# Softmax denominators in the second attention: reciprocal moved onto the Vector engine, with the Activation copy and the GpSimd power removed

A Trainium2 kernel in raw Bass, reviewed for correctness before it was run.

## The reference

~~~python
import numpy as np
import jax
import jax.numpy as jnp
def _softmax(x, axis=-1):
    return jax.nn.softmax(x, axis=axis)
def _gelu(x):
    return jax.nn.gelu(x, approximate=True)
def _silu(x):
    return jax.nn.silu(x)
def _sigmoid(x):
    return jax.nn.sigmoid(x)
def _layernorm(x, axis=-1, eps=1e-05):
    m = jnp.mean(x, axis=axis, keepdims=True)
    v = jnp.var(x, axis=axis, keepdims=True)
    return (x - m) / jnp.sqrt(v + eps)
def _scatter_add(tgt, idx, src, axis=0):
    return tgt.at[idx].add(src)
def _segment_sum(src, seg, n):
    return jax.ops.segment_sum(src, seg, n)
kernel_name = 'mk_xattn_ffn_d2_seqx_r4_cfa015'
def setup_inputs(seed: int=0):
    np.random.seed(seed)
    _w = jnp.asarray
    def _rec_inputs():
        import jax
        import jax.numpy as jnp
        _rk = jax.random.key(seed)
        x = -0.0002928 + 1 * jax.random.normal(jax.random.fold_in(_rk, 1), (4, 512, 256), jnp.float32)
        _lenS = 512 - jax.random.randint(jax.random.fold_in(_rk, 7), (4,), 0, max(1, 512 // 4) + 1, jnp.int32)
        _lenS2 = 512 - jax.random.randint(jax.random.fold_in(_rk, 8), (4,), 0, max(1, 512 // 4) + 1, jnp.int32)
        _ctx_1024P = jax.random.normal(jax.random.fold_in(_rk, 11), (4, 16, 256), jnp.float32)
        _ctx_1024c = jax.random.dirichlet(jax.random.fold_in(_rk, 511), 0.3 * jnp.ones((16,), jnp.float32), (4, 512))
        _ctx_1024t = jnp.einsum('bsk,bkd->bsd', _ctx_1024c, _ctx_1024P)
        _ctx_1024t = _ctx_1024t * jax.lax.rsqrt(jnp.mean(jnp.square(_ctx_1024t)) + 1e-12) * 0.953939
        ctx_1024 = -1.39393e-06 + 0.999914 * (_ctx_1024t + 0.3 * jax.random.normal(jax.random.fold_in(_rk, 611), (4, 512, 256), jnp.float32))
        _validS = jnp.arange(512)[None, :] < _lenS[:, None]
        _validS2 = jnp.arange(512)[None, :] < _lenS2[:, None]
        _causal = jnp.tril(jnp.ones((512, 512), dtype=bool))
        mask_SxS2_bk1 = jnp.broadcast_to(_validS2[0:1, :], (512, 512))
        return (x, ctx_1024, mask_SxS2_bk1)
    x, ctx_1024, mask_SxS2_bk1 = _rec_inputs()
    def _L0_xattn_setup():
        import jax, jax.numpy as jnp
        import numpy as np
        D_MODEL = 256
        NHEAD = 16
        HEAD_DIM = D_MODEL // NHEAD
        B, SQ, SK = (2, 512, 512)
        key = jax.random.key(seed)
        ks = jax.random.split(key, 12)
        s = 0.02
        inp = {'q': jax.random.normal(ks[0], (B, SQ, D_MODEL), jnp.float32), 'k': jax.random.normal(ks[1], (B, SK, D_MODEL), jnp.float32), 'v': jax.random.normal(ks[2], (B, SK, D_MODEL), jnp.float32), 'causal_mask': jnp.triu(jnp.ones((SQ, SK), jnp.bool_), k=1), 'Wq': jax.random.normal(ks[3], (D_MODEL, D_MODEL), jnp.float32) * s, 'bq': jnp.zeros((D_MODEL,), jnp.float32), 'Wk': jax.random.normal(ks[4], (D_MODEL, D_MODEL), jnp.float32) * s, 'bk': jnp.zeros((D_MODEL,), jnp.float32), 'Wv': jax.random.normal(ks[5], (D_MODEL, D_MODEL), jnp.float32) * s, 'bv': jnp.zeros((D_MODEL,), jnp.float32), 'Wo': jax.random.normal(ks[6], (D_MODEL, D_MODEL), jnp.float32) * s, 'bo': jnp.zeros((D_MODEL,), jnp.float32)}
        return inp
    _L0_xattn_all = _L0_xattn_setup()
    _L0_xattn_in = {k: v for k, v in _L0_xattn_all.items() if k in ('Wq', 'bq', 'Wk', 'bk', 'Wv', 'bv', 'Wo', 'bo')}
    del _L0_xattn_all
    def _L0_ffn_setup():
        import jax, jax.numpy as jnp
        import numpy as np
        B, S, D, F, E = (4, 512, 256, 1024, 8)
        key = jax.random.key(seed)
        ks = jax.random.split(key, 7)
        s1 = 1.0 / np.sqrt(D)
        s2 = 1.0 / np.sqrt(F)
        x = jax.random.normal(ks[0], (B, S, D), dtype=jnp.float32)
        W1 = jax.random.uniform(ks[1], (E, D, F), jnp.float32, -s1, s1)
        b1 = jax.random.uniform(ks[2], (E, F), jnp.float32, -s1, s1)
        W2 = jax.random.uniform(ks[3], (E, F, D), jnp.float32, -s2, s2)
        b2 = jax.random.uniform(ks[4], (E, D), jnp.float32, -s2, s2)
        Wr = jax.random.uniform(ks[5], (D, E), jnp.float32, -s1, s1)
        br = jax.random.uniform(ks[6], (E,), jnp.float32, -s1, s1)
        return {'x': x, 'W1': W1, 'b1': b1, 'W2': W2, 'b2': b2, 'Wr': Wr, 'br': br}
    _L0_ffn_all = _L0_ffn_setup()
    _L0_ffn_in = {k: v for k, v in _L0_ffn_all.items() if k in ('W1', 'b1', 'W2', 'b2', 'Wr', 'br')}
    del _L0_ffn_all
    def _L1_xattn_setup():
        import jax, jax.numpy as jnp
        import numpy as np
        H, DK, DV = (16, 64, 64)
        MEM = 128
        D_MODEL = 256
        OUT_DIM = 256
        key = jax.random.key(seed)
        ks = jax.random.split(key, 12)
        B, S = (2, 512)
        scale = 1.0 / np.sqrt(D_MODEL)
        inp = {'queries': jax.random.normal(ks[0], (B, S, D_MODEL), jnp.float32), 'keys': jax.random.normal(ks[1], (B, S, D_MODEL), jnp.float32), 'values': jax.random.normal(ks[2], (B, S, D_MODEL), jnp.float32), 'wq_w': jax.random.normal(ks[3], (D_MODEL, H * DK), jnp.float32) * scale, 'wq_b': jnp.zeros((H * DK,), jnp.float32), 'wk_w': jax.random.normal(ks[4], (D_MODEL, H * DK), jnp.float32) * scale, 'wk_b': jnp.zeros((H * DK,), jnp.float32), 'wv_w': jax.random.normal(ks[5], (D_MODEL, H * DV), jnp.float32) * scale, 'wv_b': jnp.zeros((H * DV,), jnp.float32), 'mk': jax.random.normal(ks[6], (1, MEM, H * DK), jnp.float32) * (0.1 / DK), 'mv': jax.random.normal(ks[7], (1, MEM, H * DV), jnp.float32) * (0.1 / MEM), 'wo_w': jax.random.normal(ks[8], (H * DV, OUT_DIM), jnp.float32) * (1.0 / np.sqrt(H * DV)), 'wo_b': jnp.zeros((OUT_DIM,), jnp.float32)}
        return inp
    _L1_xattn_all = _L1_xattn_setup()
    _L1_xattn_in = {k: v for k, v in _L1_xattn_all.items() if k in ('wq_w', 'wq_b', 'wk_w', 'wk_b', 'wv_w', 'wv_b', 'mk', 'mv', 'wo_w', 'wo_b')}
    del _L1_xattn_all
    def _L1_ffn_setup():
        import jax, jax.numpy as jnp
        import numpy as np
        GROUP = 16
        EPS = 1e-05
        def _dequant(q, scale):
            w = q.astype(jnp.float32) / 7.5 - 1.0
            return w * jnp.repeat(scale, GROUP, axis=1)
        def _qlora_linear(x, q, scale, bias, la, lb):
            w = _dequant(q, scale)
            base = jnp.einsum('btd,od->bto', x, w) + bias
            lora = jnp.einsum('btr,or->bto', jnp.einsum('btd,rd->btr', x, la), lb)
            return base + lora
        def _layernorm(x, g, b):
            mu = jnp.mean(x, axis=-1, keepdims=True)
            var = jnp.mean(jnp.square(x - mu), axis=-1, keepdims=True)
            return (x - mu) * jax.lax.rsqrt(var + EPS) * g + b
        key = jax.random.key(seed)
        ks = jax.random.split(key, 6)
        D, R, B, T = (256, 32, 8, 1024)
        x = jax.random.normal(ks[0], (B, T, D), dtype=jnp.float32)
        qweights = jax.random.randint(ks[1], (6, D, D), 0, 16, dtype=jnp.int32)
        scales = jax.random.uniform(ks[2], (6, D, D // GROUP), dtype=jnp.float32)
        biases = jax.random.normal(ks[3], (6, D), dtype=jnp.float32) * 0.02
        lora_a = jax.random.normal(ks[4], (6, R, D), dtype=jnp.float32) * 0.02
        lora_b = jax.random.normal(ks[5], (6, D, R), dtype=jnp.float32) * 0.02
        ln_gamma = jnp.ones((3, D), dtype=jnp.float32)
        ln_beta = jnp.zeros((3, D), dtype=jnp.float32)
        return {'x': x, 'qweights': qweights, 'scales': scales, 'biases': biases, 'lora_a': lora_a, 'lora_b': lora_b, 'ln_gamma': ln_gamma, 'ln_beta': ln_beta}
    _L1_ffn_all = _L1_ffn_setup()
    _L1_ffn_in = {k: v for k, v in _L1_ffn_all.items() if k in ('qweights', 'scales', 'biases', 'lora_a', 'lora_b', 'ln_gamma', 'ln_beta')}
    del _L1_ffn_all
    return {'x': x, 'ctx_1024': ctx_1024, 'mask_SxS2_bk1': mask_SxS2_bk1, 'L0_xattn_Wq': _L0_xattn_in['Wq'], 'L0_xattn_bq': _L0_xattn_in['bq'], 'L0_xattn_Wk': _L0_xattn_in['Wk'], 'L0_xattn_bk': _L0_xattn_in['bk'], 'L0_xattn_Wv': _L0_xattn_in['Wv'], 'L0_xattn_bv': _L0_xattn_in['bv'], 'L0_xattn_Wo': _L0_xattn_in['Wo'], 'L0_xattn_bo': _L0_xattn_in['bo'], 'L0_ffn_W1': _L0_ffn_in['W1'], 'L0_ffn_b1': _L0_ffn_in['b1'], 'L0_ffn_W2': _L0_ffn_in['W2'], 'L0_ffn_b2': _L0_ffn_in['b2'], 'L0_ffn_Wr': _L0_ffn_in['Wr'], 'L0_ffn_br': _L0_ffn_in['br'], 'L1_xattn_wq_w': _L1_xattn_in['wq_w'], 'L1_xattn_wq_b': _L1_xattn_in['wq_b'], 'L1_xattn_wk_w': _L1_xattn_in['wk_w'], 'L1_xattn_wk_b': _L1_xattn_in['wk_b'], 'L1_xattn_wv_w': _L1_xattn_in['wv_w'], 'L1_xattn_wv_b': _L1_xattn_in['wv_b'], 'L1_xattn_mk': _L1_xattn_in['mk'], 'L1_xattn_mv': _L1_xattn_in['mv'], 'L1_xattn_wo_w': _L1_xattn_in['wo_w'], 'L1_xattn_wo_b': _L1_xattn_in['wo_b'], 'L1_ffn_qweights': _L1_ffn_in['qweights'], 'L1_ffn_scales': _L1_ffn_in['scales'], 'L1_ffn_biases': _L1_ffn_in['biases'], 'L1_ffn_lora_a': _L1_ffn_in['lora_a'], 'L1_ffn_lora_b': _L1_ffn_in['lora_b'], 'L1_ffn_ln_gamma': _L1_ffn_in['ln_gamma'], 'L1_ffn_ln_beta': _L1_ffn_in['ln_beta']}
def reference(x, ctx_1024, mask_SxS2_bk1, L0_xattn_Wq, L0_xattn_bq, L0_xattn_Wk, L0_xattn_bk, L0_xattn_Wv, L0_xattn_bv, L0_xattn_Wo, L0_xattn_bo, L0_ffn_W1, L0_ffn_b1, L0_ffn_W2, L0_ffn_b2, L0_ffn_Wr, L0_ffn_br, L1_xattn_wq_w, L1_xattn_wq_b, L1_xattn_wk_w, L1_xattn_wk_b, L1_xattn_wv_w, L1_xattn_wv_b, L1_xattn_mk, L1_xattn_mv, L1_xattn_wo_w, L1_xattn_wo_b, L1_ffn_qweights, L1_ffn_scales, L1_ffn_biases, L1_ffn_lora_a, L1_ffn_lora_b, L1_ffn_ln_gamma, L1_ffn_ln_beta):
    import jax
    import jax.numpy as jnp
    def _L0_xattn_ref(q, k, v, causal_mask, Wq, bq, Wk, bk, Wv, bv, Wo, bo):
        import jax, jax.numpy as jnp
        import numpy as np
        D_MODEL = 256
        NHEAD = 16
        HEAD_DIM = D_MODEL // NHEAD
        B, SQ, SK = (2, 512, 512)
        Bq, Sq, D = q.shape
        Sk = k.shape[1]
        H, Dh = (NHEAD, HEAD_DIM)
        scale = Dh ** (-0.5)
        qh = (q @ Wq.T + bq).reshape(Bq, Sq, H, Dh).transpose(0, 2, 1, 3)
        kh = (k @ Wk.T + bk).reshape(Bq, Sk, H, Dh).transpose(0, 2, 1, 3)
        vh = (v @ Wv.T + bv).reshape(Bq, Sk, H, Dh).transpose(0, 2, 1, 3)
        attn = jnp.einsum('bhqd,bhkd->bhqk', qh, kh) * scale
        attn = jnp.where(causal_mask[None, None, :, :], -jnp.inf, attn)
        attn = jax.nn.softmax(attn, axis=-1)
        out = jnp.einsum('bhqk,bhkd->bhqd', attn, vh)
        out = out.transpose(0, 2, 1, 3).reshape(Bq, Sq, D)
        return out @ Wo.T + bo
    def _L0_ffn_ref(x, W1, b1, W2, b2, Wr, br):
        import jax, jax.numpy as jnp
        import numpy as np
        B, S, D, F, E = (4, 512, 256, 1024, 8)
        b, s, d = x.shape
        e = Wr.shape[1]
        logits = x @ Wr + br
        idx = jnp.argmax(logits, axis=-1)
        probs = jax.nn.softmax(logits, axis=-1)
        gates = jnp.take_along_axis(probs, idx[..., None], axis=-1)[..., 0]
        xf = x.reshape(-1, d)
        idxf = idx.reshape(-1)
        gf = gates.reshape(-1)
        out = jnp.zeros_like(xf)
        for ei in range(e):
            h = jax.nn.gelu(xf @ W1[ei] + b1[ei], approximate=False)
            y = h @ W2[ei] + b2[ei]
            mask = (idxf == ei).astype(xf.dtype)
            out = out + y * (gf * mask)[:, None]
        return out.reshape(b, s, d)
    def _L1_xattn_ref(queries, keys, values, wq_w, wq_b, wk_w, wk_b, wv_w, wv_b, mk, mv, wo_w, wo_b):
        import jax, jax.numpy as jnp
        import numpy as np
        H, DK, DV = (16, 64, 64)
        MEM = 128
        D_MODEL = 256
        OUT_DIM = 256
        B, S, _ = queries.shape
        q = (queries @ wq_w + wq_b).reshape(B, S, H, DK).transpose(0, 2, 1, 3)
        k_proj = keys @ wk_w + wk_b
        v_proj = values @ wv_w + wv_b
        k_ext = jnp.concatenate([k_proj, jnp.broadcast_to(mk, (B, MEM, H * DK))], axis=1)
        v_ext = jnp.concatenate([v_proj, jnp.broadcast_to(mv, (B, MEM, H * DV))], axis=1)
        T = S + MEM
        k = k_ext.reshape(B, T, H, DK).transpose(0, 2, 1, 3)
        v = v_ext.reshape(B, T, H, DV).transpose(0, 2, 1, 3)
        scores = jnp.einsum('bhsd,bhtd->bhst', q, k) / jnp.sqrt(jnp.float32(DK))
        attn = jax.nn.softmax(scores, axis=-1)
        out = jnp.einsum('bhst,bhtd->bhsd', attn, v)
        out = out.transpose(0, 2, 1, 3).reshape(B, S, H * DV)
        return out @ wo_w + wo_b
    def _L1_ffn_ref(x, qweights, scales, biases, lora_a, lora_b, ln_gamma, ln_beta):
        import jax, jax.numpy as jnp
        import numpy as np
        GROUP = 16
        EPS = 1e-05
        def _dequant(q, scale):
            w = q.astype(jnp.float32) / 7.5 - 1.0
            return w * jnp.repeat(scale, GROUP, axis=1)
        def _qlora_linear(x, q, scale, bias, la, lb):
            w = _dequant(q, scale)
            base = jnp.einsum('btd,od->bto', x, w) + bias
            lora = jnp.einsum('btr,or->bto', jnp.einsum('btd,rd->btr', x, la), lb)
            return base + lora
        def _layernorm(x, g, b):
            mu = jnp.mean(x, axis=-1, keepdims=True)
            var = jnp.mean(jnp.square(x - mu), axis=-1, keepdims=True)
            return (x - mu) * jax.lax.rsqrt(var + EPS) * g + b
        h = x
        for blk in range(3):
            i0, i1 = (2 * blk, 2 * blk + 1)
            y = _qlora_linear(h, qweights[i0], scales[i0], biases[i0], lora_a[i0], lora_b[i0])
            y = _layernorm(y, ln_gamma[blk], ln_beta[blk])
            y = jax.nn.gelu(y, approximate=False)
            y = _qlora_linear(y, qweights[i1], scales[i1], biases[i1], lora_a[i1], lora_b[i1])
            h = y + h
        return h
    x = x + _L0_xattn_ref(_layernorm(x, axis=-1), ctx_1024, ctx_1024, mask_SxS2_bk1, L0_xattn_Wq, L0_xattn_bq, L0_xattn_Wk, L0_xattn_bk, L0_xattn_Wv, L0_xattn_bv, L0_xattn_Wo, L0_xattn_bo)
    x = x + _L0_ffn_ref(_layernorm(x, axis=-1), L0_ffn_W1, L0_ffn_b1, L0_ffn_W2, L0_ffn_b2, L0_ffn_Wr, L0_ffn_br)
    x = x + _L1_xattn_ref(_layernorm(x, axis=-1), ctx_1024, ctx_1024, L1_xattn_wq_w, L1_xattn_wq_b, L1_xattn_wk_w, L1_xattn_wk_b, L1_xattn_wv_w, L1_xattn_wv_b, L1_xattn_mk, L1_xattn_mv, L1_xattn_wo_w, L1_xattn_wo_b)
    x = x + _L1_ffn_ref(_layernorm(x, axis=-1), L1_ffn_qweights, L1_ffn_scales, L1_ffn_biases, L1_ffn_lora_a, L1_ffn_lora_b, L1_ffn_ln_gamma, L1_ffn_ln_beta)
    return x
_drawn_inputs = setup_inputs
def setup_inputs(seed=0):
    import zlib
    import numpy as np
    out = dict(_drawn_inputs(seed))
    spreads = {'L0_xattn_bq': (0.0, 0.8),
     'L0_xattn_bk': (0.0, 0.8),
     'L0_xattn_bv': (0.0, 0.1),
     'L0_xattn_bo': (0.0, 0.1),
     'L1_xattn_wq_b': (0.0, 0.448),
     'L1_xattn_wk_b': (0.0, 0.8),
     'L1_xattn_wv_b': (0.0, 0.1),
     'L1_xattn_wo_b': (0.0, 0.1),
     'L1_ffn_ln_gamma': (1.0, 0.2),
     'L1_ffn_ln_beta': (0.0, 0.1)}
    factors = {'L0_xattn_Wq': 8.0,
     'L0_xattn_Wk': 8.0,
     'L0_ffn_b1': 8.0,
     'L0_ffn_b2': 8.0,
     'L0_ffn_br': 4.438,
     'L1_xattn_mk': 8.0,
     'L1_xattn_mv': 8.0,
     'L1_ffn_biases': 7.918,
     'L1_ffn_lora_a': 4.787,
     'L1_ffn_lora_b': 4.796}
    for name, (base, spread) in spreads.items():
        noise = np.random.default_rng([zlib.crc32(name.encode()), seed]).standard_normal(out[name].shape)
        drawn = base * np.exp(spread * noise) if base else spread * noise
        out[name] = jnp.asarray(drawn.astype(out[name].dtype))
    for name, factor in factors.items():
        out[name] = (out[name] * factor).astype(out[name].dtype)
    return out
~~~

## The kernel before

This version passed the check below.

Parts that the change does not touch are left out, as marked.

~~~python
from contextlib import ExitStack
import concourse.bass as bass
from concourse import mybir
F32 = mybir.dt.float32
F32R = mybir.dt.float32r
BF16 = mybir.dt.bfloat16
I32 = mybir.dt.int32
U32 = mybir.dt.uint32
U8 = mybir.dt.uint8
ALU = mybir.AluOpType
ACT = mybir.ActivationFunctionType
AX = mybir.AxisListType.X
P = 128
B, S, D = 4, 512, 256
NT = S // P
DC = D // P
N_TILES = B * NT
EPS = 1e-5
H0, DH0 = 16, 16
SLOT = 32
G0 = P // SLOT
NG0 = H0 // G0
ROWS0 = 3 * DH0 + 1
MASKED = 2.0 ** 120
H1, DK = 16, 64
MEM = P
PAIRS = H1 // 2
KT1 = NT + 1
NLIN, LR, GROUP = 6, 32, 16
E, FF = 8, 1024
FC = FF // P
CT = 256
TT = CT // P
TILES = B * S // CT + E - 1
RING = 3
assert TILES % RING == 0
class Count:
    def __init__(self, sem, per, before=0):
        self.sem, self.per, self.before = sem, per, before
    def at(self, b, n):
        assert isinstance(b, int) or self.before + n > 0
        return b * self.per + (self.before + n)
    def wait(self, eng, b, n):
        at = self.at(b, n)
        if not isinstance(at, int) or at > 0:
            eng.wait_ge(self.sem, at)
    def wait_apart(self, eng, b, n, met, at):
        value = self.at(b, n)
        if not isinstance(value, int):
            value = eng.to_reg(value)
        eng.wait_ge(met, at)
        eng.wait_ge(self.sem, value)
def attention0(nc, x_all, A):
    with ExitStack() as ctx:
        def sb(name, shape, dt=F32):
            return ctx.enter_context(nc.sbuf_tensor("a0_" + name, shape, dt))
        def ps(name, shape, dt=F32):
            return ctx.enter_context(nc.psum_tensor("a0_" + name, shape, dt))
        def sem(name):
            return ctx.enter_context(nc.semaphore("a0_" + name))
# ... lines 61 to 97 left out
        M_USES = NT + 4 + NT + H0 * NT + NG0 + NG0 + NT
# ... lines 99 to 120 left out
        N_LOADS = 8 + B
# ... lines 122 to 145 left out
        def _(pool):
# ... lines 147 to 158 left out
            with pool.Fori(0, B) as b:
                stats_done.wait(pool, b, 3)
                pool.tensor_tensor(rstd[:], rstd[:], minus_half[:], ALU.pow).then_inc(rstd_ready.sem, 1)
        @block.scalar
        def _(act):
# ... lines 164 to 172 left out
        def _(dve):
# ... lines 174 to 184 left out
            with dve.Fori(0, B) as b:
# ... lines 186 to 233 left out
                def turn_maxima(g):
# ... lines 235 to 240 left out
                    dve.engine_nop().then_inc(m_free.sem, 1)
                def normalize(g):
                    m = filled()
                    dve.reciprocal(recip[:], m).then_inc(recip_ready.sem, 1)
                    recip_ready.wait(dve, b, g + 1)
                    dve.tensor_tensor(o_norm[:, g, :], o_raw[:], recip[:], ALU.mult).then_inc(m_free.sem, 1)
                for i in range(0, G0 * NT, 3):
                    maxima(i)
# ... lines 249 to 271 left out
        def _(pe):
# ... lines 273 to 275 left out
            with pe.Fori(0, B) as b:
# ... lines 277 to 322 left out
                def scores(g, j):
# ... lines 324 to 334 left out
                    mm.then_inc(s_full.sem, 1)
                def times_v(g, kt):
                    exp_done.wait(pe, b, 8 * g + 2 * kt + 2)
                    if kt == 0 and g:
# ... lines 339 to 371 left out
def route(nc, x_all, xn_all, slot, gate, owner, A):
    with ExitStack() as ctx:
        def sb(name, shape, dt=F32):
            return ctx.enter_context(nc.sbuf_tensor("r_" + name, shape, dt))
        def ps(name, shape, dt=F32):
            return ctx.enter_context(nc.psum_tensor("r_" + name, shape, dt))
        def sem(name):
            return ctx.enter_context(nc.semaphore("r_" + name))
# ... lines 380 to 437 left out
        def _(pool):
# ... lines 439 to 454 left out
            with pool.Fori(0, B) as b:
                stats_done.wait(pool, b, 3)
                pool.tensor_tensor(rstd[:], rstd[:], minus_half[:], ALU.pow).then_inc(rstd_ready.sem, 1)
                xn_ready.wait(pool, b, 1)
                pool.tensor_copy(xn_all[:, bass.ds(b * NT, NT), :], xn[:]).then_inc(kept.sem, 1)
# ... lines 460 to 471 left out
        def _(dve):
            dve.wait_ge(loaded, 32)
            with dve.Fori(0, B) as b:
# ... lines 475 to 494 left out
                dve.tensor_tensor(logits[:, bass.ds(b * NT, NT), :], p_l[:],
                                  br[:].unsqueeze(1).broadcast_to([P, NT, E]), ALU.add).then_inc(l_read.sem, 1)
                kept.wait(dve, b, 1)
            dve.wait_ge(l_read.sem, B)
# ... lines 499 to 516 left out
            dve.wait_ge(ranked, 1)
            p_sum_v = p_sum[:].rearrange("p (t e) -> p t e", e=E)
            step(dve.memset(prior[:, 0, :], 0.0))
            for t in range(1, N_TILES):
                step(dve.tensor_tensor(prior[:, t, :], p_sum_v[:, t - 1, :], prior[:, t - 1, :], ALU.add))
            step(dve.tensor_tensor(count[:], p_sum_v[:, N_TILES - 1, :], prior[:, N_TILES - 1, :], ALU.add))
            step(dve.tensor_tensor(over[:], count[:].unsqueeze(2).broadcast_to([P, E, B * S // CT]), steps_of[:],
                                   ALU.is_gt))
            step(dve.tensor_reduce(tiles[:], over[:], AX, ALU.add))
# ... lines 526 to 528 left out
            step(dve.tensor_tensor(end[:], start[:], tiles[:], ALU.add))
            step(dve.tensor_tensor(past[:], tile_id[:], end[:].unsqueeze(1).broadcast_to([P, TILES, E]), ALU.is_ge))
            step(dve.tensor_reduce(owner_f[:], past[:], AX, ALU.add))
            dve.tensor_scalar(owner[:], owner_f[:], float(E - 1), None, ALU.min)
            step(dve.tensor_scalar(start[:], start[:], float(CT), None, ALU.mult))
            step(dve.tensor_tensor(prior[:], prior[:], start[:].unsqueeze(1).broadcast_to([P, N_TILES, E]), ALU.add))
            step(dve.tensor_tensor(prior[:], p_rank[:].rearrange("p (t e) -> p t e", e=E), prior[:], ALU.add))
            step(dve.tensor_tensor(prior[:], prior[:], one_hot[:], ALU.mult))
# ... lines 537 to 539 left out
        def _(pe):
# ... lines 541 to 559 left out
            pe.matmul(p_rank[:], before[:], hot, start=True, stop=True)
            pe.matmul(p_sum[:], ones[:], hot, start=True, stop=True).then_inc(ranked, 1)
def experts(nc, x_all, slot, gate, owner, A):
    with ExitStack() as ctx:
        def sb(name, shape, dt=F32):
            return ctx.enter_context(nc.sbuf_tensor("e_" + name, shape, dt))
        def ps(name, shape, dt=F32):
            return ctx.enter_context(nc.psum_tensor("e_" + name, shape, dt))
        def sem(name):
            return ctx.enter_context(nc.semaphore("e_" + name))
# ... lines 570 to 594 left out
        TURNS = TILES // RING
# ... lines 596 to 646 left out
        def _(dve):
            with dve.Fori(0, TURNS) as i:
                for r in range(RING):
# ... lines 650 to 652 left out
                    if r:
                        y_stored.wait(dve, i, 16 * r)
                    dve.tensor_tensor(y[:, r, :, :], p_y[:, :, 0:D], b2[:, r, :].unsqueeze(1).broadcast_to([P, TT, D]),
                                      ALU.add).then_inc(y_ready.sem, 1)
            dve.wait_ge(gathered, 16 * N_TILES)
# ... lines 658 to 662 left out
        def _(pe):
            pe.wait_ge(consts, 1)
            with pe.Fori(0, TURNS) as i:
                for r in range(RING):
# ... lines 667 to 673 left out
                    for c in range(FC + 2):
# ... lines 675 to 682 left out
                        if c >= 2:
                            d = c - 2
                            h_ready.wait(pe, i, FC * r + d + 1)
                            if d == 0 and r:
                                y_ready.wait(pe, i, r)
                            for t in range(TT):
# ... lines 689 to 692 left out
def mixture(nc, x_all, A):
    with nc.sbuf_tensor("slot", [P, N_TILES], U32) as slot, nc.sbuf_tensor("gate", [P, N_TILES], F32) as gate, \
         nc.sbuf_tensor("owner", [P, TILES], I32) as owner:
        with nc.sbuf_tensor("xn_all", [P, N_TILES, D], F32) as xn_all:
            route(nc, x_all, xn_all, slot, gate, owner, A)
        experts(nc, x_all, slot, gate, owner, A)
def attention1(nc, x_all, A):
    with ExitStack() as ctx:
        def sb(name, shape, dt=F32):
            return ctx.enter_context(nc.sbuf_tensor("a1_" + name, shape, dt))
        def ps(name, shape, dt=F32):
            return ctx.enter_context(nc.psum_tensor("a1_" + name, shape, dt))
        def sem(name):
            return ctx.enter_context(nc.semaphore("a1_" + name))
        HD = H1 * DK
        ROWS = DK + 1
        HELD = 4
        assert PAIRS % HELD == 0
        wq, wk, wv = sb("wq", [P, DC, HD]), sb("wk", [P, DC, HD]), sb("wv", [P, DC, HD])
        wo = sb("wo", [P, PAIRS, D])
        bv = sb("bv", [P, HD])
        bo = sb("bo", [P, D])
        bqk = sb("bqk", [P, 2, PAIRS])
        ident = sb("ident", [P, P])
        ones = sb("ones", [P, DK])
        ctx_t = sb("ctx_t", [P, DC, S])
        xn_t = sb("xn_t", [P, DC, S])
        stats = sb("stats", [P, NT, 6])
        mean_var = sb("mean_var", [P, NT, 2])
        rstd = sb("rstd", [P, NT])
        minus_half = sb("minus_half", [P, NT])
        minus_one = sb("minus_one", [P, 1])
        full = sb("full", [P, 2, S])
        hi = sb("hi", [P, 2, S], F32R)
        lo = sb("lo", [P, 2, S], F32R)
        q_hh = sb("q_hh", [P, 2 * HELD, S], F32R)
        k_hl = sb("k_hl", [P, 2 * HELD, S], F32R)
        q_lm = sb("q_lm", [ROWS, 2 * HELD, S], F32R)
        k_h1 = sb("k_h1", [ROWS, 2 * HELD, S], F32R)
        mem_hl = sb("mem_hl", [P, H1, MEM], F32R)
        mem_h1 = sb("mem_h1", [ROWS, H1, MEM], F32R)
        v = sb("v", [P, 2, NT, 2 * P])
        mem_v = sb("mem_v", [P, HD])
        probs = sb("probs", [P, KT1, 2, S])
        max_ctx = sb("max_ctx", [P, 2 * NT])
        max_mem = sb("max_mem", [P, 2 * NT])
        mx = sb("mx", [P, 2 * NT])
        neg_max = sb("neg_max", [2 * NT, P], F32R)
        recip = sb("recip", [P, S])
        o_norm = sb("o_norm", [P, PAIRS, S])
        xn = o_norm[:, PAIRS - 2:PAIRS, :].rearrange("p a (t d) -> p (a t) d", d=D)
        p_s = ps("p_s", [P, 2, 2, S])
        p_m = ps("p_m", [P, 2, S])
        p_o = ps("p_o", [P, S])
        p_sum = ps("p_sum", [P, S])
        STEPS = (("query", "maximum", "score", "maximum", "score", "maximum", "times_v"),
                 ("key", "maximum", "score", "maximum", "score", "times_v"),
                 ("maximum", "score", "maximum", "score", "maximum", "times_v", "totals"),
                 ("maximum", "score", "maximum", "score", "times_v", "value"),
                 ("turn", "score", "score", "times_v", "value", "total", "rows"))
        PER_MAX = 2 * (NT + 1)
        def steps(p, kt, ahead):
            for what in STEPS[kt]:
                if what == "value" and (p % 2 == 0 or p == PAIRS - 1):
                    continue
                if what == "rows" and (p != PAIRS - 3 or not ahead):
                    continue
                if not ahead and (what in ("query", "key") and p + 2 >= PAIRS
                                  or what in ("maximum", "turn") and p + 1 >= PAIRS):
                    continue
                yield what
        FILLS = {"query": 1, "key": 1, "maximum": 1, "turn": 1, "value": 1, "rows": NT}
        DVE_FILLS = {"maximum": 1, "value": 1, "rows": NT}
        def fills(kinds, last_p=PAIRS - 1, last=None):
            return sum(kinds.get(w, 0) for p in range(last_p + 1) for kt in range(KT1) for w in steps(p, kt, True))
        BEFORE = NT + 4 + 2 + PER_MAX + 1
        DVE_BEFORE = NT + 2 + PER_MAX
        PER = fills(FILLS) + 2 + NT
# ... lines 771 to 776 left out
        xn_ready = Count(sem("xn_ready"), 1)
        biased = Count(sem("biased"), 1)
        m_full = Count(sem("m_full"), PER, BEFORE)
        m_free = Count(sem("m_free"), fills(DVE_FILLS) + 2 + NT, DVE_BEFORE)
        hi_ready = Count(sem("hi_ready"), 2 * PAIRS)
        full_ready = Count(sem("full_ready"), 2 * PAIRS)
        split_ready = Count(sem("split_ready"), 2 * PAIRS)
        stacked = Count(sem("stacked"), 16 * 12 * PAIRS)
        mx_ready = Count(sem("mx_ready"), PAIRS)
        nm_ready = Count(sem("nm_ready"), PAIRS)
        nm_in = Count(sem("nm_in"), 16 * PAIRS)
        s_full = Count(sem("s_full"), KT1 * PAIRS)
        exp_done = Count(sem("exp_done"), KT1 * PAIRS)
        pv_done = Count(sem("pv_done"), KT1 * PAIRS)
        two_added = Count(sem("two_added"), 2 * PAIRS)
        summed = Count(sem("summed"), 3 * PAIRS)
        o_read = Count(sem("o_read"), PAIRS)
        sum_read = Count(sem("sum_read"), PAIRS)
        recip_ready = Count(sem("recip_ready"), PAIRS)
        norm_ready = Count(sem("norm_ready"), PAIRS)
        added = Count(sem("added"), NT)
        block = ctx.enter_context(nc.Block())
        class Fill:
            def __init__(self, start=0):
                self.n = start
            def bank(self):
                self.n += 1
                return p_m[:, (BEFORE + self.n - 1) % 2, :]
        @block.sync
        def _(sp):
            for dst, src in ((xn_t[:].rearrange("p c n -> p (c n)"), A["L1_mk"]), (bqk[:], A["L1_bqk"]),
                             (wq[:], A["L1_wq"]), (wk[:], A["L1_wk"]), (wv[:], A["L1_wv"]), (wo[:], A["L1_wo"]),
                             (bv[:], A["L1_bv"].partition_broadcast(P)), (bo[:], A["L1_bo"].partition_broadcast(P)),
                             (mem_v[:], A["L1_mv"])):
                sp.dma_start(dst, src).then_inc(loaded, 16)
            sp.wait_ge(prep, 3)
            for i in range(2):
# ... lines 814 to 833 left out
            def turn(b, ahead):
                for p in range(PAIRS):
                    if ahead or p + 2 < PAIRS:
                        stack(b, p + 2)
                    if ahead or p + 1 < PAIRS:
                        bring_maxima(b, p + 1)
                    if p == PAIRS - 3 and ahead:
                        m_full.wait(sp, b, fills(FILLS, p))
                        sp.dma_start(ctx_t[:], A["ctx_t"][b + 1]).then_inc(ctx_in.sem, 16)
            sp.dma_start(ctx_t[:], A["ctx_t"][0]).then_inc(ctx_in.sem, 16)
            stack(-1, PAIRS)
            stack(-1, PAIRS + 1)
            bring_maxima(-1, PAIRS)
            with sp.Fori(0, B - 1) as b:
                turn(b, True)
            turn(B - 1, False)
        @block.gpsimd
        def _(pool):
            pool.memset(ident[:], 0.0)
            pool.memset(ones[:], 1.0)
            pool.memset(minus_half[:], -0.5)
            pool.memset(minus_one[:], -1.0)
            pool.memset(k_h1[:].bitcast(F32), 1.0)
            pool.memset(mem_h1[:].bitcast(F32), 1.0).then_inc(filled_s, 1)
            pool.wait_ge(filled_s, 1)
            pool.affine_select(out=ident[:], in_=ident[:], compare_op=ALU.not_equal, fill=1.0, base=0,
                               pattern=[[-1, P]], channel_multiplier=1).then_inc(consts, 1)
            pool.wait_ge(loaded, 16 * 9)
            def invert_deviation(b):
                stats_done.wait(pool, b, 3 + 3)
                pool.tensor_tensor(rstd[:], rstd[:], minus_half[:], ALU.pow).then_inc(rstd_ready.sem, 1)
            def bias(b):
                xn_ready.wait(pool, b, 1 + 1)
                xb = x_all[:, bass.ds((b + 1) * NT, NT), :]
                pool.tensor_tensor(xb, xb, bo[:].unsqueeze(1).broadcast_to([P, NT, D]), ALU.add)\
                    .then_inc(biased.sem, 1)
            def add_two(b, p, i):
                pv_done.wait(pool, b, KT1 * p + 2 * i + 2)
                pool.tensor_tensor(probs[:, 2 * i + 1], probs[:, 2 * i], probs[:, 2 * i + 1], ALU.add)\
                    .then_inc(two_added.sem, 1)
            def invert_sums(b, p):
                sum_read.wait(pool, b, p + 1)
                pool.tensor_tensor(recip[:], recip[:], minus_one[:].broadcast_to([P, S]), ALU.pow)\
                    .then_inc(recip_ready.sem, 1)
            def turn(b, ahead):
                for p in range(PAIRS):
                    add_two(b, p, 0)
                    if p:
                        invert_sums(b, p - 1)
                    if ahead and p == PAIRS - 4:
                        invert_deviation(b)
                    add_two(b, p, 1)
                    if ahead and p == PAIRS - 2:
                        bias(b)
                invert_sums(b, PAIRS - 1)
            invert_deviation(-1)
            bias(-1)
            with pool.Fori(0, B - 1) as b:
                turn(b, True)
            turn(B - 1, False)
        @block.scalar
        def _(act):
            act.wait_ge(loaded, 16 * 9)
            act.wait_ge(mem_in, 16 * 6)
            def project(b, p, n, m):
                split_ready.wait(act, b, 2 * p + n - 1)
                stacked.wait(act, b, 16 * 12 * p)
                act.activation(full[:, n, :], m, ACT.Identity, bias=bqk[:, n, p % PAIRS:p % PAIRS + 1],
                               scale=(DK ** -0.5, 1.0)[n]).then_inc(full_ready.sem, 1)
                act.activation(hi[:, n, :], m, ACT.Identity, bias=bqk[:, n, p % PAIRS:p % PAIRS + 1],
                               scale=(DK ** -0.5, 1.0)[n]).then_inc(hi_ready.sem, 1)
            def exps(b, p, kt):
                s_full.wait(act, b, KT1 * p + kt + 1)
                if p and kt in (0, 2):
                    two_added.wait(act, b, 2 * (p - 1) + kt // 2 + 1)
                elif p:
                    summed.wait(act, b, 3 * (p - 1) + (kt + 1) // 2)
                act.activation(probs[:, kt, :, :], p_s[:, (KT1 * p + kt) % 2, :, :], ACT.Exp).then_inc(exp_done.sem, 1)
            def read_output(b, p):
                pv_done.wait(act, b, KT1 * (p + 1))
                act.activation(o_norm[:, p, :], p_o[:], ACT.Copy).then_inc(o_read.sem, 1)
            def read_sums(b, p):
                summed.wait(act, b, 3 * (p + 1))
                if p:
                    norm_ready.wait(act, b, p)
                act.activation(recip[:], p_sum[:], ACT.Copy).then_inc(sum_read.sem, 1)
            def turn(b, ahead):
                fill = Fill()
                for p in range(PAIRS):
                    for kt in range(KT1):
                        heads = 0
                        for what in steps(p, kt, ahead):
                            if what in ("query", "key"):
                                m = fill.bank()
                                m_full.wait(act, b, fill.n)
                                project(b, p + 2, ("query", "key").index(what), m)
                            elif what in FILLS:
                                for _ in range(FILLS[what]):
                                    fill.bank()
                            elif what == "score":
                                heads += 1
                                if heads == 2:
                                    exps(b, p, kt)
                            elif what == "times_v" and kt == 0 and p:
                                read_output(b, p - 1)
                        if kt == 3 and p:
                            read_sums(b, p - 1)
                read_output(b, PAIRS - 1)
                read_sums(b, PAIRS - 1)
            fill = Fill(PER - BEFORE + NT)
            for p in range(2):
                for n in range(2):
                    m = fill.bank()
                    m_full.wait(act, -1, fill.n)
                    project(-1, PAIRS + p, n, m)
            with act.Fori(0, B - 1) as b:
                turn(b, True)
            turn(B - 1, False)
        @block.vector
        def _(dve):
            dve.wait_ge(loaded, 16 * 9)
            dve.wait_ge(consts, 1)
            mem_keys = xn_t[:].rearrange("p c n -> p (c n)")
            flat = lambda t: t[:].rearrange("p c n -> p (c n)")
            dve.tensor_scalar(bqk[:, 0, :], bqk[:, 0, :], DK ** -0.5, None, ALU.mult).then_inc(prep, 1)
            dve.tensor_copy(flat(hi), mem_keys).then_inc(prep, 1)
            dve.wait_ge(prep, 2)
# ... lines 961 to 986 left out
            def values(b, fill, group, half):
# ... lines 988 to 990 left out
                dve.tensor_tensor(v[:, group % 2, 2 * half:2 * half + 2, :], m.rearrange("p (t d) -> p t d", t=2),
                                  cols.unsqueeze(1).broadcast_to([P, 2, 2 * P]), ALU.add).then_inc(m_free.sem, 1)
            def split(b, p, n):
                hi_ready.wait(dve, b, 2 * p + n + 1)
                if n == 0:
                    stacked.wait(dve, b, 16 * 12 * p)
                dve.tensor_tensor(lo[:, n, :], full[:, n, :], hi[:, n, :].bitcast(F32),
                                  ALU.subtract).then_inc(split_ready.sem, 1)
            def maximum(b, fill, i):
                m = fill.bank()
                m_full.wait(dve, b, fill.n)
                head, t = i // (NT + 1), i % (NT + 1)
                if t < NT:
                    dve.tensor_reduce(max_ctx[:, NT * head + t:NT * head + t + 1], m, AX, ALU.max)\
                       .then_inc(m_free.sem, 1)
                else:
                    dve.tensor_reduce(max_mem[:, NT * head:NT * (head + 1)],
                                      m.rearrange("p (t n) -> p t n", n=MEM), AX, ALU.max)\
                       .then_inc(m_free.sem, 1)
            def join_maxima(b, done):
                m_free.wait(dve, b, done)
                dve.tensor_tensor(mx[:], max_ctx[:], max_mem[:], ALU.max).then_inc(mx_ready.sem, 1)
            def turn_maxima(b, fill, p):
                m = fill.bank()
                m_full.wait(dve, b, fill.n)
                nm_in.wait(dve, b, 16 * p)
                dve.tensor_scalar(neg_max[:], m[0:2 * NT, 0:P], -1.0, None, ALU.mult)\
                   .then_inc(nm_ready.sem, 1)
            def normalize(b, p):
                recip_ready.wait(dve, b, p + 1)
                dve.tensor_tensor(o_norm[:, p, :], o_norm[:, p, :], recip[:], ALU.mult).then_inc(norm_ready.sem, 1)
            def turn(b, ahead):
                fill = Fill()
                freed = 0
                for p in range(PAIRS):
                    i = 0
                    for kt in range(KT1):
                        for what in steps(p, kt, ahead):
                            freed += DVE_FILLS.get(what, 0)
                            if what == "maximum":
                                maximum(b, fill, i)
                                i += 1
                                if i == PER_MAX:
                                    join_maxima(b, freed)
                            elif what == "turn":
                                turn_maxima(b, fill, p + 1)
                            elif what == "value":
                                values(b, fill, p // 2 + 1, kt - 3)
                            elif what == "rows":
                                turned_rows(b, fill)
                            elif what in FILLS:
                                fill.bank()
                        if kt in (1, 2) and (ahead or p + 2 < PAIRS):
                            split(b, p + 2, kt - 1)
                    if p:
                        normalize(b, p - 1)
                    if ahead and p == PAIRS - 5:
                        begin_norm(b)
                    if ahead and p == PAIRS - 4:
                        end_norm(b)
                if ahead:
                    for half in range(2):
                        values(b, fill, 4, half)
                normalize(b, PAIRS - 1)
                xb = x_all[:, bass.ds(b * NT, NT), :]
                biased.wait(dve, b, 1)
                for t in range(NT):
                    m = fill.bank()
                    m_full.wait(dve, b, fill.n)
                    dve.tensor_tensor(xb[:, t, :], xb[:, t, :], m[:, 0:D], ALU.add).then_inc(m_free.sem, 1)
            fill = Fill(PER - BEFORE)
            begin_norm(-1)
            end_norm(-1)
            turned_rows(-1, fill)
# ... lines 1065 to 1070 left out
            for i in range(PER_MAX):
                maximum(-1, fill, i)
            join_maxima(-1, m_free.per)
            turn_maxima(-1, fill, PAIRS)
# ... lines 1075 to 1078 left out
        def _(pe):
# ... lines 1080 to 1083 left out
            class Banks(Fill):
# ... lines 1085 to 1087 left out
                def free(self, count=m_free, n=None):
                    if len(self.readers) >= 2:
                        before, at = self.readers[-2]
                        before.wait(pe, self.b, at)
                    if n is None:
                        self.freed += 1
# ... lines 1094 to 1105 left out
            def project(b, banks, p, n):
                m = banks.free(full_and_hi, 2 * p + n + 1)
                if p == PAIRS:
                    if n == 0:
                        m_free.wait(pe, b, banks.freed)
                    else:
                        ctx_in.wait(pe, b, 16 + 16)
                w, src = ((wq, xn_t), (wk, ctx_t))[n]
                at = P * (p % PAIRS)
                for c in range(DC):
                    mm = pe.matmul(m, w[:, c, at:at + P], src[:, c, :], start=(c == 0), stop=(c == DC - 1))
                done(mm)
            full_and_hi = hi_ready
            def values(b, banks, group, half):
                m = banks.free()
                at = 2 * P * (group % 4)
                for i in range(2):
                    t = 2 * half + i
                    for c in range(DC):
                        mm = pe.matmul(m[:, 2 * P * i:2 * P * (i + 1)], ctx_t[:, c, P * t:P * (t + 1)],
                                       wv[:, c, at:at + 2 * P], start=(c == 0), stop=(c == DC - 1))
                done(mm)
            def maximum(b, banks, p, i):
                head, t = i // (NT + 1), i % (NT + 1)
                s = 2 * (p % HELD) + head
# ... lines 1131 to 1133 left out
                if t < NT:
                    done(pe.matmul(m, q_hh[:, s, P * t:P * (t + 1)], k_hl[:, s, :], start=True, stop=True))
                else:
                    for t in range(NT):
                        mm = pe.matmul(m[:, MEM * t:MEM * (t + 1)], q_hh[:, s, P * t:P * (t + 1)],
# ... lines 1139 to 1144 left out
            def score(b, p, kt, i):
                n = KT1 * p + kt
                if kt == 0 and i == 0:
                    nm_in.wait(pe, b, 16 * (p + 1))
                if n >= 2 and i == 0:
                    exp_done.wait(pe, b, n - 1)
                s = 2 * (p % HELD) + i
                if kt < NT:
                    first, second = (t[:, s, P * kt:P * (kt + 1)] for t in (k_hl, k_h1))
                else:
                    first, second = (t[:, 2 * p + i, :] for t in (mem_hl, mem_h1))
                pe.matmul(p_s[:, n % 2, i, :], first, q_hh[:, s, :], start=True, stop=False)
                mm = pe.matmul(p_s[:, n % 2, i, :], second, q_lm[:, s, :], start=False, stop=True)
                if i == 1:
                    mm.then_inc(s_full.sem, 1)
            def times_v(b, p, kt):
                exp_done.wait(pe, b, KT1 * p + kt + 1)
                if kt == 0 and p:
                    o_read.wait(pe, b, p)
                for i in range(2):
                    if kt < NT:
                        vh = v[:, p // 2 % 2, kt, P * (p % 2) + DK * i:P * (p % 2) + DK * (i + 1)]
                    else:
                        vh = mem_v[:, P * p + DK * i:P * p + DK * (i + 1)]
                    mm = pe.matmul(p_o[DK * i:DK * (i + 1), :], vh, probs[:, kt, i, :],
                                   start=(kt == 0), stop=(kt == KT1 - 1))
                mm.then_inc(pv_done.sem, 1)
            def total(b, p, n):
                if n < 2:
                    two_added.wait(pe, b, 2 * p + n + 1)
                if n == 0 and p:
                    sum_read.wait(pe, b, p)
                for i in range(2):
                    mm = pe.matmul(p_sum[DK * i:DK * (i + 1), :], ones[:], probs[:, (1, 3, 4)[n], i, :],
                                   start=(n == 0), stop=(n == 2))
                mm.then_inc(summed.sem, 1)
            def turn(b, ahead):
                m_free.wait(pe, b, 0)
                nm_ready.wait(pe, b, 1)
                banks = Banks(b)
                for p in range(PAIRS):
                    i = 0
                    for kt in range(KT1):
                        head = 0
                        for what in steps(p, kt, ahead):
                            if what in ("query", "key"):
                                project(b, banks, p + 2, ("query", "key").index(what))
                            elif what == "maximum":
                                maximum(b, banks, p + 1, i)
                                i += 1
                            elif what == "turn":
                                turn_maxima(b, banks, p + 1)
                            elif what == "score":
                                score(b, p, kt, head)
                                head += 1
                            elif what == "times_v" and kt:
                                times_v(b, p, kt - 1)
                            elif what == "times_v" and p:
                                times_v(b, p - 1, KT1 - 1)
                            elif what == "value":
                                values(b, banks, p // 2 + 1, kt - 3)
                            elif what == "total":
                                total(b, p, 0)
                            elif what == "totals" and p:
                                total(b, p - 1, 1)
                                total(b, p - 1, 2)
                            elif what == "rows":
                                turn_rows(b, banks)
                times_v(b, PAIRS - 1, KT1 - 1)
                total(b, PAIRS - 1, 1)
                total(b, PAIRS - 1, 2)
# ... lines 1216 to 1218 left out
                for t in range(NT):
                    m = banks.free()
                    if t == 0:
                        norm_ready.wait(pe, b, PAIRS)
                    for p in range(PAIRS):
                        mm = pe.matmul(m[:, 0:D], o_norm[:, p, P * t:P * (t + 1)], wo[:, p, :],
                                       start=(p == 0), stop=(p == PAIRS - 1))
                    done(mm)
                assert not ahead or (banks.n == m_full.per and banks.freed == m_free.per)
            banks = Banks(-1, m_full.per - BEFORE, m_free.per - DVE_BEFORE)
            turn_rows(-1, banks)
# ... lines 1230 to 1234 left out
            for i in range(PER_MAX):
                maximum(-1, banks, PAIRS, i)
            turn_maxima(-1, banks, PAIRS)
            with pe.Fori(0, B - 1) as b:
                turn(b, True)
            turn(B - 1, False)
def feed_forward1(nc, x_all, A):
    with ExitStack() as ctx:
        def sb(name, shape, dt=F32):
            return ctx.enter_context(nc.sbuf_tensor("f1_" + name, shape, dt))
        def ps(name, shape, dt=F32):
            return ctx.enter_context(nc.psum_tensor("f1_" + name, shape, dt))
        def sem(name):
            return ctx.enter_context(nc.semaphore("f1_" + name))
        STREAMS = 2
        BLOCKS = NLIN // 2
# ... lines 1251 to 1269 left out
        NORMS = BLOCKS + 1
# ... lines 1271 to 1284 left out
        TURNS = B // STREAMS
# ... lines 1286 to 1315 left out
        def _(act):
            act.wait_ge(loaded, 16 * 7)
            with act.Fori(0, TURNS) as i:
                for blk in range(BLOCKS):
                    for u in range(STREAMS):
                        t_full[u].wait(act, i, 2 * blk + 1)
                        act.activation(h_t[:, u, :, :], p_t[:, u, :, :], ACT.Copy).then_inc(h_t_ready[u].sem, 1)
                    for u in range(STREAMS):
                        t_full[u].wait(act, i, 2 * blk + 2)
# ... lines 1325 to 1424 left out
def store_x(nc, x_all, A):
    with nc.semaphore("stored") as stored, nc.Block() as block:
# ... lines 1427 to 1432 left out
def build(nc, A, stages):
    with ExitStack() as ctx:
        x_all = ctx.enter_context(nc.sbuf_tensor("x_all", [P, N_TILES, D], F32))
# ... lines 1436 to 1488 left out
STAGES = (attention0, mixture, attention1, feed_forward1)
def program(nc, arrays):
    A = {k: nc.dram_tensor("in_" + k, v.shape, U8 if v.dtype == bool else mybir.dt.from_np(v.dtype),
                              kind="ExternalInput").ap()
         for k, v in arrays.items()}
    A["out"] = nc.dram_tensor("out", [B, S, D], F32, kind="ExternalOutput").ap()
    for name in ("x_slots", "y_slots"):
        A[name] = nc.dram_tensor(name, [TILES * CT, D], F32, kind="Internal").ap()
# ... lines 1497 to 1506 left out
~~~

## The change

The softmax sums of a pair of heads used to travel through three engines: ScalarE copied them out of PSUM, GpSimd raised them to the power -1, and VectorE multiplied the output by the result. Now VectorE takes the reciprocal straight from `p_sum` and multiplies immediately afterwards, which saves a pass on each of the other two engines and two cross-engine hops. The step sits in the last key tile of the next pair, ahead of the value and row work, so that `p_sum` is free when TensorE starts the next sums. One wait on `norm_ready` at the end of ScalarE's turn replaces the per-pair waits that went away with `read_sums`.

~~~diff
--- before.py
+++ after.py
@@ -720,9 +720,8 @@
         stats = sb("stats", [P, NT, 6])
         mean_var = sb("mean_var", [P, NT, 2])
         rstd = sb("rstd", [P, NT])
         minus_half = sb("minus_half", [P, NT])
-        minus_one = sb("minus_one", [P, 1])
         full = sb("full", [P, 2, S])
         hi = sb("hi", [P, 2, S], F32R)
         lo = sb("lo", [P, 2, S], F32R)
         q_hh = sb("q_hh", [P, 2 * HELD, S], F32R)
@@ -791,9 +790,8 @@
         two_added = Count(sem("two_added"), 2 * PAIRS)
         summed = Count(sem("summed"), 3 * PAIRS)
         o_read = Count(sem("o_read"), PAIRS)
         sum_read = Count(sem("sum_read"), PAIRS)
-        recip_ready = Count(sem("recip_ready"), PAIRS)
         norm_ready = Count(sem("norm_ready"), PAIRS)
         added = Count(sem("added"), NT)
         block = ctx.enter_context(nc.Block())
         class Fill:
@@ -851,9 +849,8 @@
         def _(pool):
             pool.memset(ident[:], 0.0)
             pool.memset(ones[:], 1.0)
             pool.memset(minus_half[:], -0.5)
-            pool.memset(minus_one[:], -1.0)
             pool.memset(k_h1[:].bitcast(F32), 1.0)
             pool.memset(mem_h1[:].bitcast(F32), 1.0).then_inc(filled_s, 1)
             pool.wait_ge(filled_s, 1)
             pool.affine_select(out=ident[:], in_=ident[:], compare_op=ALU.not_equal, fill=1.0, base=0,
@@ -870,23 +867,16 @@
             def add_two(b, p, i):
                 pv_done.wait(pool, b, KT1 * p + 2 * i + 2)
                 pool.tensor_tensor(probs[:, 2 * i + 1], probs[:, 2 * i], probs[:, 2 * i + 1], ALU.add)\
                     .then_inc(two_added.sem, 1)
-            def invert_sums(b, p):
-                sum_read.wait(pool, b, p + 1)
-                pool.tensor_tensor(recip[:], recip[:], minus_one[:].broadcast_to([P, S]), ALU.pow)\
-                    .then_inc(recip_ready.sem, 1)
             def turn(b, ahead):
                 for p in range(PAIRS):
                     add_two(b, p, 0)
-                    if p:
-                        invert_sums(b, p - 1)
                     if ahead and p == PAIRS - 4:
                         invert_deviation(b)
                     add_two(b, p, 1)
                     if ahead and p == PAIRS - 2:
                         bias(b)
-                invert_sums(b, PAIRS - 1)
             invert_deviation(-1)
             bias(-1)
             with pool.Fori(0, B - 1) as b:
                 turn(b, True)
@@ -911,13 +901,8 @@
                 act.activation(probs[:, kt, :, :], p_s[:, (KT1 * p + kt) % 2, :, :], ACT.Exp).then_inc(exp_done.sem, 1)
             def read_output(b, p):
                 pv_done.wait(act, b, KT1 * (p + 1))
                 act.activation(o_norm[:, p, :], p_o[:], ACT.Copy).then_inc(o_read.sem, 1)
-            def read_sums(b, p):
-                summed.wait(act, b, 3 * (p + 1))
-                if p:
-                    norm_ready.wait(act, b, p)
-                act.activation(recip[:], p_sum[:], ACT.Copy).then_inc(sum_read.sem, 1)
             def turn(b, ahead):
                 fill = Fill()
                 for p in range(PAIRS):
                     for kt in range(KT1):
@@ -935,12 +920,10 @@
                                 if heads == 2:
                                     exps(b, p, kt)
                             elif what == "times_v" and kt == 0 and p:
                                 read_output(b, p - 1)
-                        if kt == 3 and p:
-                            read_sums(b, p - 1)
                 read_output(b, PAIRS - 1)
-                read_sums(b, PAIRS - 1)
+                norm_ready.wait(act, b, PAIRS)
             fill = Fill(PER - BEFORE + NT)
             for p in range(2):
                 for n in range(2):
                     m = fill.bank()
@@ -1016,9 +999,13 @@
                 nm_in.wait(dve, b, 16 * p)
                 dve.tensor_scalar(neg_max[:], m[0:2 * NT, 0:P], -1.0, None, ALU.mult)\
                    .then_inc(nm_ready.sem, 1)
             def normalize(b, p):
-                recip_ready.wait(dve, b, p + 1)
+                summed.wait(dve, b, 3 * (p + 1))
+                dve.reciprocal(recip[:], p_sum[:]).then_inc(sum_read.sem, 1)
+                o_there = o_read.at(b, p + 1) if isinstance(b, int) else dve.to_reg(o_read.at(b, p + 1))
+                sum_read.wait(dve, b, p + 1)
+                dve.wait_ge(o_read.sem, o_there)
                 dve.tensor_tensor(o_norm[:, p, :], o_norm[:, p, :], recip[:], ALU.mult).then_inc(norm_ready.sem, 1)
             def turn(b, ahead):
                 fill = Fill()
                 freed = 0
@@ -1026,9 +1013,11 @@
                     i = 0
                     for kt in range(KT1):
                         for what in steps(p, kt, ahead):
                             freed += DVE_FILLS.get(what, 0)
-                            if what == "maximum":
+                            if what == "times_v" and kt == 4 and p:
+                                normalize(b, p - 1)
+                            elif what == "maximum":
                                 maximum(b, fill, i)
                                 i += 1
                                 if i == PER_MAX:
                                     join_maxima(b, freed)
@@ -1041,10 +1030,8 @@
                             elif what in FILLS:
                                 fill.bank()
                         if kt in (1, 2) and (ahead or p + 2 < PAIRS):
                             split(b, p + 2, kt - 1)
-                    if p:
-                        normalize(b, p - 1)
                     if ahead and p == PAIRS - 5:
                         begin_norm(b)
                     if ahead and p == PAIRS - 4:
                         end_norm(b)
~~~

## The check

The check is the build for the chip, then a run in the instruction-level simulator with its race detector on. The run must end, and the outputs must be finite and agree with the reference within bounds. The ways it can end:

A. it passes
B. a data race: two accesses to the same memory (SBUF, PSUM or DRAM) that nothing orders, a PSUM bank conflict among them
C. a semaphore race: a wait that different increments can meet, or an increment or clear that is not ordered with a wait and can change what the wait sees
D. deadlock or hang: instructions wait on each other for ever, whether the build finds the cycle, the simulator stops, or the run times out
E. NaN or inf turns up in an output or on the way
F. wrong values: finite, but they differ from the reference by more than the check allows
G. a read of memory that was never written or still holds another tile's data, or an access out of bounds
H. the build refuses the kernel: no space, an operand or instruction that the hardware rules do not allow, or a check of the builder such as low-precision accumulation
I. the chip stops the program with an error

## The review, before the run

**`p_sum` (PE writes, DVE reads).** `summed.wait(dve, b, 3 * (p + 1))` follows all three `total` calls of pair p. PE opens the next group only after `if n == 0 and p: sum_read.wait(pe, b, p)`, and `sum_read` is now raised by the reciprocal itself. Pair 0 of the next turn has no such wait. It is covered by `norm_ready.wait(pe, b, PAIRS)` before the output projection, since the last multiply follows the last reciprocal. Counts are 24 for `summed` and 8 each for `sum_read` and `norm_ready` per turn, as declared.

**Deadlock at kt = 4.** PE runs turn, two scores, times_v, value, total, rows. `total(b, p, 0)` now depends on DVE's `normalize(p - 1)`.
- DVE runs turn, normalize, value, rows, so normalize precedes everything that PE issues after `total`.
- Normalize needs `summed` = 3p, from "totals" at kt = 2, and `o_read` = p, from ScalarE at kt = 0. Both come earlier.
- Placed after "rows", as the old call was, it would deadlock at p = 5; the new place avoids that.
- At the turn's end ScalarE waits for eight `norm_ready`. DVE's last normalize needs PE's group-4 values, the last sums and `read_output(b, PAIRS - 1)`, which ScalarE issues before its wait. There is no cycle.

**`probs`, the waits lost with `read_sums`.** This is easy to miss. `exps` at kt = 4 waits only for `3 * (p - 1) + 2`, although `total(p - 1, 2)`, the third increment, reads `probs[:, 4]`. The old `read_sums` at kt = 3 supplied that third count. The order still holds: `s_full.wait(act, b, KT1 * p + kt + 1)` is met by a score that PE issues at kt = 4, after "totals" at kt = 2. The PSUM page of the Trainium skill says matmuls complete in program order, and this code already relies on it wherever only the last matmul of a group increments. Pair 0 of the next turn has no `probs` wait, and the new `norm_ready.wait(act, b, PAIRS)` covers it: it implies `summed` = 24 and the GpSimd adds behind that.

**`o_norm` and `p_o`.** DVE waits for `o_read` before the multiply. PE reads `o_norm` after eight `norm_ready`. ScalarE rewrites a slot only after a `pv_done` that PE raises after its projection. The `xn` alias in slots 6 and 7 is read by PE's rows at p = 5, before `pv_done` lets `read_output(b, 6)` write. `p_o` at the next turn's first pair is ordered through `o_read`, normalize and `norm_ready`.

**`recip`, least trusted.** Read after write is guarded by `sum_read.wait(dve, b, p + 1)`. Write after read has no direct wait.
- In most pairs `join_maxima` waits for `m_free` from DVE work issued after the previous multiply.
- In the last turn, pairs 6 and 7 have no maxima, splits, values or rows, so each reciprocal directly follows the previous multiply on the same engine. The reads come first in an in-order engine, so this is sound unless the detector demands a semaphore even for a same-engine write after read.

**GpSimd.** `add_two`, `invert_deviation` and `bias` keep their own waits. `filled_s` still hangs on the last memset. The visible uses of `minus_one` and `recip_ready` are all removed.

**Waits and registers.** `o_there` uses `to_reg` as `wait_apart` does. In the final turn b is an int and so is the value. Each semaphore involved is raised only by compute instructions of a single engine and only grows, so a greater-or-equal wait is not ambiguous.

**Rules and numerics.** `reciprocal` from PSUM to SBUF in fp32 is already used in attention0. The input is one full 2 KiB bank with all 128 partitions written, 64 by each of the two matmuls of a `total`. The sums are positive, because each exponent is shifted by its row maximum. The new `if` branch takes only "times_v", which is in no fill table, so bank counting is unchanged.

Chances: A 0.78, B 0.10, C 0.02, D 0.03, E 0.01, F 0.02, G 0.01, H 0.02, I 0.01.

Forecast: A

## The result

The version failed with a data race.

~~~text
RaceCondition: Single-core race (core 0)
WRITE(a1_recip) without proper synchronization with prior op READ(a1_recip) which is DVE instruction #1113, but this WRITE is only synchronized with DVE instructions through #1112.
Prior Instruction I-4651 : DVE TensorTensor wait:S[a1_o_read]>=R[DVE_tmp_4647] out=[dt.float32@a1_o_norm_set+3072:[[4096, 128], [1, 512]]] in=[dt.float32@a1_o_norm_set+3072:[[4096, 128], [1, 512]], dt.float32@a1_recip_set:[[512, 128], [1, 512]]] op=AluOpType.mult  update:S[a1_norm_ready]++1
Current Instruction I-4663 : DVE Reciprocal wait:S[a1_summed]>=R[DVE_tmp_4660] out=[dt.float32@a1_recip_set:[[512, 128], [1, 512]]] in=[dt.float32@a1_p_sum_set:[[512, 128], [1, 512]]]  update:S[a1_sum_read]++1
~~~

## The repair

A later version passed the same check. Against the failing version:

~~~diff
--- before.py
+++ after.py
@@ -994,23 +994,24 @@
                 m_free.wait(dve, b, done)
                 dve.tensor_tensor(mx[:], max_ctx[:], max_mem[:], ALU.max).then_inc(mx_ready.sem, 1)
             def turn_maxima(b, fill, p):
                 m = fill.bank()
                 m_full.wait(dve, b, fill.n)
                 nm_in.wait(dve, b, 16 * p)
                 dve.tensor_scalar(neg_max[:], m[0:2 * NT, 0:P], -1.0, None, ALU.mult)\
                    .then_inc(nm_ready.sem, 1)
             def normalize(b, p):
+                if p:
+                    norm_ready.wait(dve, b, p)
                 summed.wait(dve, b, 3 * (p + 1))
                 dve.reciprocal(recip[:], p_sum[:]).then_inc(sum_read.sem, 1)
-                o_there = o_read.at(b, p + 1) if isinstance(b, int) else dve.to_reg(o_read.at(b, p + 1))
                 sum_read.wait(dve, b, p + 1)
-                dve.wait_ge(o_read.sem, o_there)
+                o_read.wait(dve, b, p + 1)
                 dve.tensor_tensor(o_norm[:, p, :], o_norm[:, p, :], recip[:], ALU.mult).then_inc(norm_ready.sem, 1)
             def turn(b, ahead):
                 fill = Fill()
                 freed = 0
                 for p in range(PAIRS):
                     i = 0
                     for kt in range(KT1):
                         for what in steps(p, kt, ahead):
                             freed += DVE_FILLS.get(what, 0)
~~~

## Why

**The fault.** In the old code the reader and the writer of `recip` sat on different engines, and a semaphore separated one pair from the next. ScalarE's `read_sums` did `if p: norm_ready.wait(act, b, p)` before it wrote `recip` again. The change removed `read_sums` and made VectorE the writer, through `dve.reciprocal(recip[:], p_sum[:])`. It did not carry that wait over. The new wait, `norm_ready.wait(act, b, PAIRS)`, stands at the end of ScalarE's turn and orders nothing between two pairs of one turn on VectorE.

The new `normalize` waits for `summed`, `sum_read` and `o_read`. None of them is raised by the previous pair's multiply, which reads `recip` and raises only `norm_ready`. `summed` leads back through `total` to `sum_read.wait(pe, b, p)`, so it proves that the previous reciprocal is done but not the previous multiply. This fits the message: the write "is only synchronized with DVE instructions through #1112", while the read is #1113, the next one.

**Which pair.** One partition of `o_norm` holds 8 × 512 = 4096 elements, and offset 3072 = 6 × 512 is pair 6. The reading multiply is therefore `normalize(b, 6)`, and the next write of `recip` is `normalize(b, 7)`. Both waits printed in the message compare against registers. In the integer turn `B - 1`, `o_there` stays a plain integer, so this is a turn of the `Fori` loop.

Counting the steps shows why this pair. Every pair of a looped turn has 3 + 2 + 3 + 2 = 10 maxima over kt = 0 to 3. After the tenth, `join_maxima` does `m_free.wait(dve, b, done)`, on increments from VectorE instructions issued after the previous multiply. That covers multiply 0 to 5 against reciprocal 1 to 6.

`normalize(b, 6)` runs at p = 7, kt = 4. After it come only `values(b, fill, 4, half)` twice and `normalize(b, 7)`. The two adds raise `m_free`, but VectorE does not wait for it there. The change from one turn to the next is covered: TensorE waits for eight `norm_ready` before the projection, and VectorE waits for that projection's `m_full`.

The last turn has the same gap twice. With `ahead` false, p = 7 has no maxima, so multiply 5 and reciprocal 6 have no covering wait; multiply 6 and reciprocal 7 have none either, as in a looped turn. The message shown names only the looped case; this one follows from the code.

**The repair.** The lines `if p: norm_ready.wait(dve, b, p)` remove the fault. The multiply of pair p − 1 raises `norm_ready` to 8b + p, which is the value awaited before pair p's reciprocal. This adds a real completion wait and covers the last turn too. Pair 0 needs none, for the reason just given.

Replacing `o_there` and its `wait_ge` by `o_read.wait(dve, b, p + 1)` waits for the same count on the same semaphore. It has nothing to do with the race.

**Not settled.** No run separates the two edits; the message and the counts decide between them. Nor does the evidence show that the multiply ever reads a wrong `recip`. The message reports a missing order, not a wrong value.

## On a chip

The evidence shown does not establish harm on a chip. The Trainium skill's VectorE page reports stale data for a same-engine read after write without a semaphore, and its TensorE page calls VectorE's queue strict FIFO, but neither measures a write after read like this one. At the reported place two other VectorE adds also lie between the read and the write, so real damage looks unlikely there, though it is not ruled out.

## The review in hindsight

The review named the right buffer and hazard under "`recip`, least trusted", with "Write after read has no direct wait", and then chose A with only 0.10 on B. The step that went wrong is "The reads come first in an in-order engine, so this is sound unless the detector demands a semaphore even for a same-engine write after read." Whether the detector accepts issue order was the open question, and it was settled by assumption. In places the kernel does not lean on issue order on VectorE: `join_maxima` waits on `m_free`, and `normalize` waits on `sum_read`, both raised by VectorE. Those guard reads after writes, but they should have raised the odds.

The trace was also loose. "In the last turn, pairs 6 and 7 have no maxima" is wrong for pair 6, because `maximum` is skipped there only when `p + 1 >= PAIRS`, although reciprocals 6 and 7 do directly follow the previous multiply in that turn. The gap is also not confined to the last turn. In every looped turn `normalize(b, 7)` follows `normalize(b, 6)` with only two `values` in between and no wait on their increments. "In most pairs" left this one uncounted.

The review followed the removed `read_sums` for `probs`, but never said that its `norm_ready.wait(act, b, p)` had been the guard on `recip`. Its deadlock, `p_sum` and `probs` arguments agree with the repaired version passing.

## What to carry to other kernels

When a buffer's writer moves onto the engine that also reads it, list the waits the old writer made and carry over the one that protected the last read. The race detector here did not take same-engine issue order as ordering for a write after a read; it wanted an explicit drain, or a wait that leads back, directly or through another engine, to an increment by the reading instruction or by a later compute instruction on VectorE. Where such a wait is only incidental, as in `join_maxima`, count it for every pass, and above all for the last pass of a turn, where the steps that supply it drop out.
